# A change to a kernel

A Trainium2 kernel in raw Bass. Each change is traced through the code before it is run; then its result is given, and at the end why.

## The inputs

From the reference program:

~~~python
kernel_name = 'mk_adaln_d2_jaxref_r8_5e7a4c'
~~~

The reference program's inputs, by name, type and shape:

~~~text
L0_attn_x: float32 [8, 512, 128]
L0_attn_Wq: float32 [128, 1024]
L0_attn_Wk: float32 [128, 256]
L0_attn_Wv: float32 [128, 256]
L0_attn_Wo: float32 [1024, 128]
L0_ffn_w_gate: float32 [352, 128]
L0_ffn_w_up: float32 [352, 128]
L0_ffn_w_down: float32 [128, 352]
L0_c: float32 [8, 128]
L0_wmod: float32 [128, 768]
L1_attn_Wq: float32 [128, 128]
L1_attn_bq: float32 [128]
L1_attn_Wk: float32 [128, 128]
L1_attn_bk: float32 [128]
L1_attn_Wv: float32 [128, 128]
L1_attn_bv: float32 [128]
L1_attn_Wo: float32 [128, 128]
L1_attn_bo: float32 [128]
L1_attn_rel_bias_table: float32 [32, 16]
L1_attn_grep_W: float32 [8, 8]
L1_attn_grep_b: float32 [8]
L1_attn_grep_a: float32 [1, 16, 1, 1]
L1_ffn_w_gate: float32 [352, 128]
L1_ffn_w_up: float32 [352, 128]
L1_ffn_w_down: float32 [128, 352]
L1_c: float32 [8, 128]
L1_wmod: float32 [128, 768]
~~~

## The kernel

This version passes the check below. Parts that the changes do not touch are left out, as marked.

~~~python
from contextlib import ExitStack
import numpy as np
import concourse.bass as bass
from concourse import mybir
F32 = mybir.dt.float32
BF16 = mybir.dt.bfloat16
FP16 = mybir.dt.float16
I32 = mybir.dt.int32
ALU = mybir.AluOpType
ACT = mybir.ActivationFunctionType
X = mybir.AxisListType.X
B, L, D = 8, 512, 128
QT = L // 128
TILES = B * QT
H0, KV0, DH0 = 16, 4, 64
G0 = H0 // KV0
PAIRS = H0 // 2
LN_EPS = 1e-5
SHIFT = 1024.0
WSCALE = 1024.0
NR = 4
BLK, INNER = 16, 352
FW = 6 * D + INNER
def modulation(nc, ctx, sb, c, wmod, out_t, out_bc, ident, tag):
    with ExitStack() as ex:
        def tsb(name, shape, dt=F32):
            return ex.enter_context(nc.sbuf_tensor(f"{tag}_{name}", shape, dt))
        def psb(name, shape, dt=F32):
            return ex.enter_context(nc.psum_tensor(f"{tag}_{name}", shape, dt))
        def sem(name):
            return ex.enter_context(nc.semaphore(f"{tag}_{name}"))
        c_sb = tsb("c", [B, D])
        e_sb = tsb("e", [B, D])
        s_sb = tsb("s", [B, D])
        cT = tsb("cT", [D, B])
        cB = tsb("cB", [D, B, 128])
        w = tsb("w", [D, 6 * D])
        mag = tsb("mag", [128, B, D])
        sgn = tsb("sgn", [128, B, D])
        pT = psb("pT", [D, 512])
        pM = psb("pM", [128, 2, 512])
        loaded, exped, silu_ok, tr_ok, ct_ok = sem("loaded"), sem("exped"), sem("silu"), sem("tr"), sem("ct")
        mt_ok, bc_ok, bc_used, chain = sem("mt"), sem("bc"), sem("bcu"), sem("chain")
        block = ex.enter_context(nc.Block())
        @block.sync
        def _(sp):
            sp.dma_start(c_sb[:], c).then_inc(loaded, 16)
            sp.dma_start(w[:], wmod).then_inc(loaded, 16)
        @block.scalar
        def _(act):
            act.wait_ge(loaded, 32)
            nc.scalar.activation(e_sb[:], c_sb[:], ACT.Exp, scale=-1.0).then_inc(exped, 1)
            for b in range(B):
                act.wait_ge(bc_ok, b + 1)
                nc.scalar.activation(out_bc[:, b, :, :], pM[:, b % 2, :].rearrange("p (a d) -> p a d", d=D),
                                     ACT.Copy).then_inc(bc_used, 1)
        @block.tensor
        def _(pe):
            pe.wait_ge(silu_ok, 1)
            nc.tensor.transpose(pT[:, 0:B], s_sb[:], ident[0:B, 0:B]).then_inc(tr_ok, 1)
            pe.wait_ge(ct_ok, 2)
            for j in range(2):
                last = nc.tensor.matmul(pT[:, 64 + j * B:64 + (j + 1) * B], w[:, j * D:(j + 1) * D], cT[:],
                                        start=True, stop=True)
            last.then_inc(mt_ok, 1)
            for b in range(B):
                if b >= 2:
                    pe.wait_ge(bc_used, b - 1)
                nc.tensor.matmul(pM[:, b % 2, :], cB[:, b, :], w[:, 2 * D:6 * D],
                                 start=True, stop=True).then_inc(bc_ok, 1)
        @block.vector
        def _(dve):
            n = [0]
            def link(ins):
                n[0] += 1
                ins.then_inc(chain, 1)
                dve.wait_ge(chain, n[0])
            dve.wait_ge(exped, 1)
            link(nc.vector.tensor_scalar(e_sb[:], e_sb[:], 1.0, None, ALU.add))
            link(nc.vector.reciprocal(e_sb[:], e_sb[:]))
            nc.vector.tensor_tensor(s_sb[:], c_sb[:], e_sb[:], ALU.mult).then_inc(silu_ok, 1)
            dve.wait_ge(tr_ok, 1)
            nc.vector.tensor_copy(cT[:], pT[:, 0:B]).then_inc(ct_ok, 1)
            nc.vector.tensor_copy(cB[:], pT[:, 0:B].unsqueeze(2).to_broadcast([D, B, 128])).then_inc(ct_ok, 1)
            dve.wait_ge(mt_ok, 1)
            nc.vector.tensor_copy(out_t[:, 0, :], pT[:, 64:64 + B])
            nc.vector.tensor_scalar(out_t[:, 1, :], pT[:, 64 + B:64 + 2 * B], 1.0, None, ALU.add)
            dve.wait_ge(bc_used, B)
            nc.vector.tensor_scalar(out_bc[:, :, 2, :], out_bc[:, :, 2, :], 1.0, None, ALU.add)
            for g in (0, 3):
                link(nc.vector.tensor_scalar(sgn[:], out_bc[:, :, g, :], 0.0, 2.0, ALU.is_ge, ALU.mult))
                link(nc.vector.tensor_scalar(mag[:].bitcast(I32), out_bc[:, :, g, :].bitcast(I32), 0x7FFFFFFF, None,
                                             ALU.bitwise_and))
                link(nc.vector.tensor_scalar(mag[:], mag[:], 0.25, None, ALU.max))
                link(nc.vector.scalar_tensor_tensor(out=out_bc[:, :, g, :], in0=sgn[:], scalar=-1.0,
                                                    in1=mag[:], op0=ALU.add, op1=ALU.mult))
FIRST, LAST = -7, 66
LOOP_FROM, PERIOD, ROUNDS = 3, 16, 3
# ... lines 99 to 101 left out
        def pair(p):
            return 0 <= p < B * PAIRS
# ... lines 104 to 164 left out
def layer0_attention(nc, x_sb, modT, mod_bc, ident, ffn_w, dram):
# ... lines 166 to 177 left out
    with ExitStack() as ex:
        def sb(name, shape, dt=F32):
            return ex.enter_context(nc.sbuf_tensor(f"a0_{name}", shape, dt))
        def psb(name, shape, dt=F32):
            return ex.enter_context(nc.psum_tensor(f"a0_{name}", shape, dt))
        def sem(name):
            return ex.enter_context(nc.semaphore(f"a0_{name}"))
# ... lines 185 to 197 left out
        wo = sb("wo", [128, PAIRS, D])
# ... lines 199 to 222 left out
        wq = probs[:, 0, 0, :, :].rearrange("p h l -> p (h l)")
        wk = probs[:, 0, 1, 0, 0:KV0 * DH0]
        wv = probs[:, 0, 1, 0, KV0 * DH0:2 * KV0 * DH0]
        wmod = probs[:, 0, 2, :, :].rearrange("p h l -> p (h l)")[:, 0:6 * D]
        chosen = probs[0:B, 0, 3, :, :].rearrange("p h (b m) -> p (h b) m", m=128)
        c_sb, e_sb, s_sb = (probs[0:B, 1, 0, 0, k * D:(k + 1) * D] for k in range(3))
        mod8 = probs[0:B, 1, 1, 0, :].rearrange("p (k d) -> p k d", k=4)
        sgn, mag = (probs[0:B, 1, 2, k, 0:2 * D].rearrange("p (k d) -> p k d", k=2) for k in range(2))
        cT = probs[:, 1, 3, 0, 0:B]
# ... lines 232 to 240 left out
        ready, exped, silu_ok, tr_ok, ct_ok, mt_ok, m8_full = (
            sem(n) for n in ("ready", "exped", "silu", "tr", "ct", "mt", "m8f"))
        modT_ok, mod8_ok, chosen_ok, chain, f_quant = (sem(n) for n in ("modt", "mod8", "chosen", "chain", "fq"))
# ... lines 244 to 256 left out
        block = ex.enter_context(nc.Block())
        LO_DVE, LO_POOL = (2, 6), (0, 1, 3, 4, 5, 7)
        N_DVE, N_POOL = len(LO_DVE), len(LO_POOL)
# ... lines 260 to 552 left out
            def link(ins):
                n_link[0] += 1
                ins.then_inc(chain, 1)
                dve.wait_ge(chain, n_link[0])
# ... lines 557 to 695 left out
        def _(pool):
# ... lines 697 to 703 left out
            def item(t, it):
# ... lines 705 to 723 left out
                elif kind == "HL":
                    b = it[1]
                    t.jobs(free, job[("HT", b)], 1)
                    nc.gpsimd.tensor_tensor(hT_lo[:, b % 2, :], hT[:], hT_hi[:, b % 2, :],
                                            ALU.subtract).then_inc(ht_done, 1)
                elif kind == "L" and it[2] in LO_POOL:
                    p, i = it[1:]
# ... lines 731 to 733 left out
                    nc.gpsimd.tensor_tensor(p_lo[:, p % 2, kt, h, :], pr, pr.bitcast(BF16)[:, 1:2 * L:2],
                                            ALU.subtract).then_inc(lo_pool, 1)
                elif kind == "W":
                    b = it[1]
                    t.jobs(free, job[it], 1)
                    nc.gpsimd.tensor_tensor(x_seq(t, b), x_seq(t, b), yg[:], ALU.add).then_inc(x_done, 1)
            run(pool, item)
KB, NB = D // BLK, INNER // BLK
K_TILES = [(0, 128), (128, 128), (256, 96)]
EXPONENT = 0x7F800000
MAGIC = 1.5 * 2.0 ** 22
TIE_DOWN = 1.0 - 2.0 ** -23
TINY = 1e-12
CURVE = (2.0 ** 23 / (4.24 ** 2 - 2.12 ** 2)) ** 0.5
LIFT = float(round((2.0 ** 23 - (CURVE * 2.12) ** 2) / 2 ** 15) * 2 ** 15)
def ffn(nc, x_sb, mod_bc, ident, w_gu, w_dn, tag):
    with ExitStack() as ex:
        def sb(name, shape, dt=F32):
            return ex.enter_context(nc.sbuf_tensor(f"{tag}_{name}", shape, dt))
        def psb(name, shape):
            return ex.enter_context(nc.psum_tensor(f"{tag}_{name}", shape, F32))
        def sem(name):
            return ex.enter_context(nc.semaphore(f"{tag}_{name}"))
# ... lines 757 to 767 left out
        c1 = sb("c1", [128, QT * KB, BLK], BF16)
# ... lines 769 to 778 left out
        ps_h = psb("ps_h", [D, QT * 128])
# ... lines 780 to 786 left out
        block = ex.enter_context(nc.Block())
        def has(g):
            return 0 <= g < B
        STEPS = range(-2, B + 1)
        @block.tensor
        def _(pe):
            def gate_up(g, half):
                pe.wait_ge(hT_read, g + 1)
                if 2 * g + half >= 1:
                    pe.wait_ge(gu_read, 2 * g + half)
                for t in range(2):
                    for a in range(2):
                        last = nc.tensor.matmul(ps_gu[:, t, a, 0:INNER],
                                                hqT[:, (2 * half + t) * 128:(2 * half + t + 1) * 128],
                                                w_gu[:, a * INNER:(a + 1) * INNER], start=True, stop=True)
                last.then_inc(gu_full, 1)
            def turn(g, half):
                pe.wait_ge(q2_ok, g + 1)
                if 2 * g + half >= 1:
                    pe.wait_ge(t_read, 2 * g + half)
                for t in range(2):
                    n0 = (2 * half + t) * INNER
                    for k, (k0, rows) in enumerate(K_TILES):
                        dst = ps_t[0:rows, k // 2, (k % 2) * 256 + t * 128:(k % 2) * 256 + (t + 1) * 128]
                        last = nc.tensor.transpose(dst, q2[:].rearrange("p n k -> p (n k)")[:, n0 + k0:n0 + k0 + rows],
                                                   ident[:])
                last.then_inc(t_full, 1)
            def down(g, half):
                pe.wait_ge(t_read, 2 * g + half + 1)
                if half == 0 and g >= 1:
                    pe.wait_ge(y_read, g)
                for t in range(2):
                    for k, (k0, rows) in enumerate(K_TILES):
                        last = nc.tensor.matmul(ps_y[:, 2 * half + t, :], h2T[0:rows, k, t * 128:(t + 1) * 128],
                                                w_dn[0:rows, k, :], start=(k == 0), stop=(k == 2))
                last.then_inc(y_full, 1)
            for i in STEPS:
                if has(i):
                    gate_up(i, 1)
                if has(i - 1):
                    turn(i - 1, 0)
                    down(i - 1, 0)
                    turn(i - 1, 1)
                    down(i - 1, 1)
                if has(i + 1):
                    pe.wait_ge(q1_ok, i + 2)
                    if i + 1 >= 1:
                        pe.wait_ge(hT_read, i + 1)
                    for t in range(QT):
                        last = nc.tensor.transpose(ps_h[:, t * 128:(t + 1) * 128],
                                                   q1[:].rearrange("p n k -> p (n k)")[:, t * D:(t + 1) * D], ident[:])
                    last.then_inc(hT_full, 1)
                    gate_up(i + 1, 0)
        @block.scalar
        def _(act):
            def sigmoid(g, half):
                act.wait_ge(gu_full, 2 * g + half + 1)
                nc.scalar.activation(sig[:], ps_gu[:, :, 0, 0:INNER], ACT.Sigmoid).then_inc(sig_ok, 1)
            for i in STEPS:
                if has(i):
                    sigmoid(i, 1)
                if has(i + 1):
                    act.wait_ge(r1_ok, i + 2)
                    nc.scalar.activation(c1[:], r1[:], ACT.Square, scale=CURVE).then_inc(c1_ok, 1)
                if has(i - 1):
                    for half in range(2):
                        n = 2 * (i - 1) + half
                        act.wait_ge(t_full, n + 1)
                        if n >= 1:
                            act.wait_ge(y_full, n)
                        nc.scalar.activation(h2T[:, 0:2, :], ps_t[:, 0, :].rearrange("p (k c) -> p k c", k=2), ACT.Copy)
                        nc.scalar.activation(h2T[0:96, 2, :], ps_t[0:96, 1, 0:256], ACT.Copy).then_inc(t_read, 1)
                if has(i + 1):
                    act.wait_ge(hT_full, i + 2)
                    nc.scalar.activation(hqT[:], ps_h[:], ACT.Copy).then_inc(hT_read, 1)
                if has(i):
                    act.wait_ge(r2_ok, i + 1)
                    nc.scalar.activation(c2[:], r2[:], ACT.Square, scale=CURVE).then_inc(c2_ok, 1)
                if has(i + 1):
                    sigmoid(i + 1, 0)
                if has(i + 2):
                    act.wait_ge(rstd_ok, i + 3)
                    x = x_sb[:, QT * (i + 2):QT * (i + 3), :]
                    for t in range(QT):
                        nc.scalar.activation(xhat[:, t, :], x[:, t, :], ACT.Identity, bias=shift[:, t:t + 1],
                                             scale=rstd[:, t:t + 1]).then_inc(xhat_ok, 1)
        @block.vector
        def _(dve):
# ... lines 875 to 890 left out
            def negated_round(r, c):
                flat = "p n k -> p (n k)"
                rf, cf = r[:].rearrange(flat), c[:].rearrange(flat)
                nc.vector.scalar_tensor_tensor(out=rf, in0=cf, scalar=LIFT, in1=rf, op0=ALU.add, op1=ALU.add)
                nc.vector.drain()
                return nc.vector.scalar_tensor_tensor(out=rf, in0=cf, scalar=LIFT, in1=rf, op0=ALU.add,
                                                      op1=ALU.subtract)
            for i in STEPS:
# ... lines 899 to 912 left out
                if has(i + 1):
                    dve.wait_ge(c1_ok, i + 2)
                    negated_round(r1, c1).then_inc(n1_ok, 1)
                if has(i):
                    nc.vector.drain()
# ... lines 918 to 939 left out
        @block.gpsimd
        def _(pool):
            nc.gpsimd.memset(consts[:, 0, :], -0.5)
            nc.gpsimd.memset(consts[:, 1, :], LN_EPS)
            nc.gpsimd.memset(consts[:, 2, :], 0.0)
            nc.gpsimd.drain()
            for i in STEPS:
                if has(i - 1):
                    g = i - 1
                    pool.wait_ge(n2_ok, g + 1)
                    if g >= 1:
                        pool.wait_ge(t_full, 2 * g)
                    nc.gpsimd.tensor_tensor(q2[:], r2[:], s2[:, 1, :].unsqueeze(2).to_broadcast([128, QT * NB, BLK]),
                                            ALU.mult).then_inc(q2_ok, 1)
                if has(i + 1):
                    g = i + 1
                    pool.wait_ge(n1_ok, g + 1)
                    if g >= 1:
                        pool.wait_ge(hT_full, g)
                    nc.gpsimd.tensor_tensor(q1[:], r1[:], s1[:, 1, :].unsqueeze(2).to_broadcast([128, QT * KB, BLK]),
                                            ALU.mult).then_inc(q1_ok, 1)
                if has(i + 2):
                    g = i + 2
                    pool.wait_ge(agg, g + 1)
                    nc.gpsimd.tensor_tensor(veps[:], mv[:, :, 1], consts[:, 1, :], ALU.add)
                    nc.gpsimd.tensor_tensor(negm[:], consts[:, 2, :], mv[:, :, 0], ALU.subtract)
                    nc.gpsimd.drain()
                    if g >= 1:
                        pool.wait_ge(xhat_ok, QT * g)
                    nc.gpsimd.tensor_tensor(rstd[:], veps[:], consts[:, 0, :], ALU.pow)
                    nc.gpsimd.drain()
                    nc.gpsimd.tensor_tensor(shift[:], negm[:], rstd[:], ALU.mult).then_inc(rstd_ok, 1)
H1, DH1 = 16, 8
NBUCK = 32
NG = 2 * H1
NW = 3 * D + NG
HB = B // 2
def layer1_weights(nc, ex, mod_bc, ident, dram, tag, w_all, b_hl, wo_g, bo_hl, bias, grep_a):
    with ExitStack() as e2:
        def tsb(name, shape, dt=F32):
            return e2.enter_context(nc.sbuf_tensor(f"{tag}_{name}", shape, dt))
        w = tsb("w", [D, 4, D])
        gw = tsb("gw", [D, 8])
        gws = tsb("gws", [D, 2])
        gm = tsb("gm", [D, NG])
        mask = tsb("mask", [D, H1])
        bq = tsb("bq", [D, 1])
        gb = tsb("gb", [1, 8])
        gbs = tsb("gbs", [1, 2])
        bo = tsb("bo", [1, D])
        b_all = tsb("b_all", [1, NW])
        b_lo = tsb("b_lo", [1, NW], FP16)
        bo_g = tsb("bo_g", [1, B * D])
        bo_lo = tsb("bo_lo", [1, B * D], FP16)
        table = tsb("table", [128, NBUCK, H1])
        pt = e2.enter_context(nc.psum_tensor(f"{tag}_pt", [D, 512], F32))
        pg = e2.enter_context(nc.psum_tensor(f"{tag}_pg", [D, 512], F32))
        loaded, masked, turned, biased, b_hi_ok, lo_ok, moved = (
            e2.enter_context(nc.semaphore(f"{tag}_{n}"))
            for n in ("loaded", "masked", "turned", "biased", "bhi", "lo", "moved"))
        block = e2.enter_context(nc.Block())
        LOADS = 14
        scale = DH1 ** -0.5
        @block.sync
        def _(sp):
            loads = [(w[:, k, :], dram[n]) for k, n in enumerate(("wq", "wk", "wv", "wo"))]
            loads += [(mask[:], dram["mask"]), (bq[:], dram["bq"].rearrange("(p o) -> p o", o=1)),
                      (gb[:], dram["gb"].rearrange("(o n) -> o n", o=1)),
                      (table[:].rearrange("p n h -> p (n h)"),
                       dram["table"].rearrange("(o n) h -> o (n h)", o=1).to_broadcast([128, NBUCK * H1])),
                      (grep_a[:], dram["ga"].rearrange("a h b c -> a (h b c)").to_broadcast([128, H1])),
                      (bo[:], dram["bo"].rearrange("(o n) -> o n", o=1))]
            loads += [(b_all[:, k * D:(k + 1) * D], dram[n].rearrange("(o n) -> o n", o=1))
                      for k, n in enumerate(("bq", "bk", "bv"))]
            loads += [(gw[:], dram["gw"])]
            assert len(loads) == LOADS
            for dst, src in loads:
                sp.dma_start(dst, src).then_inc(loaded, 16)
            sp.wait_ge(lo_ok, 1)
            sp.dma_start(b_hl[1:2, :], b_lo[:]).then_inc(moved, 16)
            sp.dma_start(bo_hl[1:2, :], bo_lo[:]).then_inc(moved, 16)
            sp.wait_ge(moved, 32)
        @block.gpsimd
        def _(pool):
            pool.wait_ge(loaded, LOADS * 16)
            flat = bias[:].rearrange("p t s h -> p (t s) h")
            for rel in range(1 - B, B):
                row = -rel if rel <= 0 else NBUCK // 2 + rel
                n = B - abs(rel)
                first = rel if rel >= 0 else -rel * B
                nc.gpsimd.tensor_copy(flat[:, first:first + (n - 1) * (B + 1) + 1:B + 1, :],
                                      table[:, row:row + 1, :].to_broadcast([128, n, H1]))
        @block.vector
        def _(dve):
            dve.wait_ge(loaded, LOADS * 16)
            nc.vector.tensor_reduce(gws[:], gw[:].rearrange("p (c j) -> p c j", c=2), axis=X, op=ALU.add)
            nc.vector.tensor_reduce(gbs[:], gb[:].rearrange("p (c j) -> p c j", c=2), axis=X, op=ALU.add)
            nc.vector.drain()
            for c in range(2):
                last = nc.vector.tensor_scalar(gm[:, c * H1:(c + 1) * H1], mask[:], gws[:, c:c + 1], None, ALU.mult)
            last.then_inc(masked, 1)
            nc.vector.tensor_tensor(bo_g[:].rearrange("o (b d) -> o b d", d=D), mod_bc[0:1, :, 0, :],
                                    bo[:].unsqueeze(1).to_broadcast([1, B, D]), ALU.mult)
            dve.wait_ge(turned, 1)
            nc.vector.tensor_tensor(b_all[:, 3 * D:NW].rearrange("o (c h) -> o c h", c=2),
                                    pg[0:1, 64:64 + NG].rearrange("o (c h) -> o c h", c=2),
                                    gbs[:].unsqueeze(2).to_broadcast([1, 2, H1]), ALU.add)
            nc.vector.tensor_scalar(b_all[:, 0:D], b_all[:, 0:D], scale, None, ALU.mult)
            nc.vector.drain()
            nc.vector.tensor_copy(b_hl[0:1, :], b_all[:])
            nc.vector.tensor_copy(bo_hl[0:1, :], bo_g[:])
            nc.vector.drain()
            nc.vector.tensor_tensor(b_lo[:], b_all[:], b_hl[0:1, :], ALU.subtract)
            nc.vector.tensor_tensor(bo_lo[:], bo_g[:], bo_hl[0:1, :], ALU.subtract).then_inc(lo_ok, 1)
            nc.vector.tensor_copy(w_all[:, 3 * D:NW], pg[:, 0:NG])
            nc.vector.tensor_tensor(wo_g[:], pg[:, 2 * D:3 * D].unsqueeze(1).to_broadcast([D, B, D]),
                                    mod_bc[:, :, 0, :], ALU.mult)
        @block.scalar
        def _(act):
            act.wait_ge(turned, 1)
            nc.scalar.activation(w_all[:, 0:D], pt[:, 0:D], ACT.Copy, scale=scale)
            nc.scalar.activation(w_all[:, D:3 * D], pt[:, D:3 * D], ACT.Copy)
        @block.tensor
        def _(pe):
            pe.wait_ge(masked, 1)
            for k in range(3):
                nc.tensor.transpose(pt[:, k * D:(k + 1) * D], w[:, k, :], ident[:])
            nc.tensor.transpose(pg[:, 2 * D:3 * D], w[:, 3, :], ident[:])
            nc.tensor.matmul(pg[:, 0:NG], w[:, 0, :], gm[:], start=True, stop=True)
            nc.tensor.matmul(pg[0:1, 64:64 + NG], bq[:], gm[:], start=True, stop=True).then_inc(turned, 1)
def layer1_attention(nc, x_sb, modT, mod_bc, ident, dram):
    tag = "a1"
    with ExitStack() as ex:
        def sb(name, shape, dt=F32):
            return ex.enter_context(nc.sbuf_tensor(f"{tag}_{name}", shape, dt))
        def psb(name, shape):
            return ex.enter_context(nc.psum_tensor(f"{tag}_{name}", shape, F32))
        def sem(name):
            return ex.enter_context(nc.semaphore(f"{tag}_{name}"))
        w_all = sb("w_all", [D, NW])
        b_hl = sb("b_hl", [2, NW], FP16)
        wo_g = sb("wo_g", [D, B, D])
        bo_hl = sb("bo_hl", [2, B * D], FP16)
        ones = sb("ones", [2, 128], FP16)
        bias = sb("bias", [128, B, B, H1])
        grep_a = sb("grep_a", [128, H1])
        layer1_weights(nc, ex, mod_bc, ident, dram, tag, w_all, b_hl, wo_g, bo_hl, bias, grep_a)
# ... lines 1087 to 1119 left out
        block = ex.enter_context(nc.Block())
        def has(r):
            return 0 <= r < QT
        job = {}
        def number(*key):
            job[key] = len(job)
# ... lines 1126 to 1140 left out
        def bank_of(*key):
            return ps_r[:, job[key] % 2, :]
# ... lines 1143 to 1409 left out
def program(nc, t, out):
    with ExitStack() as ex:
        def sb(name, shape, dt=F32):
            return ex.enter_context(nc.sbuf_tensor(name, shape, dt))
        x_sb = sb("x_sb", [128, TILES, D])
        ident = sb("ident", [128, 128])
        modT = sb("modT", [D, 2, B])
        mod_bc = sb("mod_bc", [128, B, 4, D])
        ffn_w = [(sb(f"w_gu{f}", [D, 2 * INNER]), sb(f"w_dn{f}", [128, 3, D])) for f in range(2)]
# ... lines 1419 to 1422 left out
        ffn(nc, x_sb, mod_bc, ident, *ffn_w[0], "f0")
        modulation(nc, ex, sb, t["c1"], t["wmod1"], modT, mod_bc, ident, "m1")
        layer1_attention(nc, x_sb, modT, mod_bc, ident, dict(
            wq=t["wq1"], wk=t["wk1"], wv=t["wv1"], wo=t["wo1"], bq=t["bq1"], bk=t["bk1"], bv=t["bv1"], bo=t["bo1"],
            table=t["table"], gw=t["gw"], gb=t["gb"], ga=t["ga"], mask=t["mask"]))
        ffn(nc, x_sb, mod_bc, ident, *ffn_w[1], "f1")
        with ExitStack() as e2:
            stored = e2.enter_context(nc.semaphore("stored"))
            block = e2.enter_context(nc.Block())
            @block.sync
            def _(sp):
                sp.dma_start(out.rearrange("b (t p) d -> p (b t) d", p=128), x_sb[:]).then_inc(stored, 16)
                sp.wait_ge(stored, 16)
NAMES = {
    "x": "L0_attn_x", "wq0": "L0_attn_Wq", "wk0": "L0_attn_Wk", "wv0": "L0_attn_Wv", "wo0": "L0_attn_Wo",
# ... lines 1438 to 1443 left out
def tables():
# ... lines 1445 to 1447 left out
    cos = np.tile(np.cos(emb).T, (2, 1)).astype(np.float32) / np.float32(WSCALE)
    sin = np.sin(emb).T.astype(np.float32) / np.float32(WSCALE)
    sin[:DH0 // 2] *= -1
    sin = np.tile(sin, (2, 1))
    return {"ident": np.eye(128, dtype=np.float32), "cos": cos, "sin": sin,
            "mask": np.repeat(np.eye(H1, dtype=np.float32), DH1, axis=0)}
def kernel(**inputs):
# ... lines 1455 to 1458 left out
    arrays["gw"] = np.ascontiguousarray(np.tile(arrays["gw"].T, (H1, 1)))
    arrays.update(tables())
    args = {k: nc.dram_tensor(f"in_{k}", a.shape, mybir.dt.from_np(a.dtype), kind="ExternalInput").ap()
            for k, a in arrays.items()}
    out = nc.dram_tensor("out_x", (B, L, D), F32, kind="ExternalOutput").ap()
# ... lines 1464 to 1467 left out
~~~

## The check

Each version is built for the chip and then run in the instruction-level simulator with its race detector on. The run must end, and the outputs must be finite and agree with the reference within bounds. A version can fail by a data race, a semaphore race, a deadlock, NaN or inf, wrong values, a read of memory that it has not written, or a refusal by the build. The simulator fills memory that was never written with NaN and refuses most reads of bytes that still belong to an earlier tile.

## Change 1, to the kernel above

~~~diff
--- before.py
+++ after.py
@@ -19,81 +19,13 @@
 SHIFT = 1024.0
 WSCALE = 1024.0
 NR = 4
+H1, DH1 = 16, 8
+NBUCK = 32
+NG = 2 * H1
+NW = 3 * D + NG
+HB = B // 2
 BLK, INNER = 16, 352
 FW = 6 * D + INNER
-def modulation(nc, ctx, sb, c, wmod, out_t, out_bc, ident, tag):
-    with ExitStack() as ex:
-        def tsb(name, shape, dt=F32):
-            return ex.enter_context(nc.sbuf_tensor(f"{tag}_{name}", shape, dt))
-        def psb(name, shape, dt=F32):
-            return ex.enter_context(nc.psum_tensor(f"{tag}_{name}", shape, dt))
-        def sem(name):
-            return ex.enter_context(nc.semaphore(f"{tag}_{name}"))
-        c_sb = tsb("c", [B, D])
-        e_sb = tsb("e", [B, D])
-        s_sb = tsb("s", [B, D])
-        cT = tsb("cT", [D, B])
-        cB = tsb("cB", [D, B, 128])
-        w = tsb("w", [D, 6 * D])
-        mag = tsb("mag", [128, B, D])
-        sgn = tsb("sgn", [128, B, D])
-        pT = psb("pT", [D, 512])
-        pM = psb("pM", [128, 2, 512])
-        loaded, exped, silu_ok, tr_ok, ct_ok = sem("loaded"), sem("exped"), sem("silu"), sem("tr"), sem("ct")
-        mt_ok, bc_ok, bc_used, chain = sem("mt"), sem("bc"), sem("bcu"), sem("chain")
-        block = ex.enter_context(nc.Block())
-        @block.sync
-        def _(sp):
-            sp.dma_start(c_sb[:], c).then_inc(loaded, 16)
-            sp.dma_start(w[:], wmod).then_inc(loaded, 16)
-        @block.scalar
-        def _(act):
-            act.wait_ge(loaded, 32)
-            nc.scalar.activation(e_sb[:], c_sb[:], ACT.Exp, scale=-1.0).then_inc(exped, 1)
-            for b in range(B):
-                act.wait_ge(bc_ok, b + 1)
-                nc.scalar.activation(out_bc[:, b, :, :], pM[:, b % 2, :].rearrange("p (a d) -> p a d", d=D),
-                                     ACT.Copy).then_inc(bc_used, 1)
-        @block.tensor
-        def _(pe):
-            pe.wait_ge(silu_ok, 1)
-            nc.tensor.transpose(pT[:, 0:B], s_sb[:], ident[0:B, 0:B]).then_inc(tr_ok, 1)
-            pe.wait_ge(ct_ok, 2)
-            for j in range(2):
-                last = nc.tensor.matmul(pT[:, 64 + j * B:64 + (j + 1) * B], w[:, j * D:(j + 1) * D], cT[:],
-                                        start=True, stop=True)
-            last.then_inc(mt_ok, 1)
-            for b in range(B):
-                if b >= 2:
-                    pe.wait_ge(bc_used, b - 1)
-                nc.tensor.matmul(pM[:, b % 2, :], cB[:, b, :], w[:, 2 * D:6 * D],
-                                 start=True, stop=True).then_inc(bc_ok, 1)
-        @block.vector
-        def _(dve):
-            n = [0]
-            def link(ins):
-                n[0] += 1
-                ins.then_inc(chain, 1)
-                dve.wait_ge(chain, n[0])
-            dve.wait_ge(exped, 1)
-            link(nc.vector.tensor_scalar(e_sb[:], e_sb[:], 1.0, None, ALU.add))
-            link(nc.vector.reciprocal(e_sb[:], e_sb[:]))
-            nc.vector.tensor_tensor(s_sb[:], c_sb[:], e_sb[:], ALU.mult).then_inc(silu_ok, 1)
-            dve.wait_ge(tr_ok, 1)
-            nc.vector.tensor_copy(cT[:], pT[:, 0:B]).then_inc(ct_ok, 1)
-            nc.vector.tensor_copy(cB[:], pT[:, 0:B].unsqueeze(2).to_broadcast([D, B, 128])).then_inc(ct_ok, 1)
-            dve.wait_ge(mt_ok, 1)
-            nc.vector.tensor_copy(out_t[:, 0, :], pT[:, 64:64 + B])
-            nc.vector.tensor_scalar(out_t[:, 1, :], pT[:, 64 + B:64 + 2 * B], 1.0, None, ALU.add)
-            dve.wait_ge(bc_used, B)
-            nc.vector.tensor_scalar(out_bc[:, :, 2, :], out_bc[:, :, 2, :], 1.0, None, ALU.add)
-            for g in (0, 3):
-                link(nc.vector.tensor_scalar(sgn[:], out_bc[:, :, g, :], 0.0, 2.0, ALU.is_ge, ALU.mult))
-                link(nc.vector.tensor_scalar(mag[:].bitcast(I32), out_bc[:, :, g, :].bitcast(I32), 0x7FFFFFFF, None,
-                                             ALU.bitwise_and))
-                link(nc.vector.tensor_scalar(mag[:], mag[:], 0.25, None, ALU.max))
-                link(nc.vector.scalar_tensor_tensor(out=out_bc[:, :, g, :], in0=sgn[:], scalar=-1.0,
-                                                    in1=mag[:], op0=ALU.add, op1=ALU.mult))
 FIRST, LAST = -7, 66
 LOOP_FROM, PERIOD, ROUNDS = 3, 16, 3
 def pipeline():
@@ -746,7 +678,7 @@
 TINY = 1e-12
 CURVE = (2.0 ** 23 / (4.24 ** 2 - 2.12 ** 2)) ** 0.5
 LIFT = float(round((2.0 ** 23 - (CURVE * 2.12) ** 2) / 2 ** 15) * 2 ** 15)
-def ffn(nc, x_sb, mod_bc, ident, w_gu, w_dn, tag):
+def ffn(nc, x_sb, mod_bc, ident, w_gu, w_dn, tag, nxt=None):
     with ExitStack() as ex:
         def sb(name, shape, dt=F32):
             return ex.enter_context(nc.sbuf_tensor(f"{tag}_{name}", shape, dt))
@@ -788,6 +720,57 @@
         def has(g):
             return 0 <= g < B
         STEPS = range(-2, B + 1)
+        if nxt is not None:
+            dram1, modT, mod_bc1, w_all, b_hl, wo_g, bo_hl, bias, grep_a = nxt
+            c_n, sg, s_n, bo8, bo_g = (sb(n, [B, D]) for n in ("c_n", "sg", "s_n", "bo8", "bo_g"))
+            bo_hi8, bo_lo8 = sb("bo_hi8", [B, D], FP16), sb("bo_lo8", [B, D], FP16)
+            cT, wmod, m8 = sb("cT", [D, B]), sb("wmod", [D, 6 * D]), sb("m8", [B, 4, D])
+            sgn, mag, chosen = sb("sgn", [B, 2, D]), sb("mag", [B, 2, D]), sb("chosen", [B, B, 128])
+            w4, wo_t = sb("w4", [D, 4, D]), sb("wo_t", [D, D])
+            gw, gws, gm, mask = sb("gw", [D, 8]), sb("gws", [D, 2]), sb("gm", [D, NG]), sb("mask", [D, H1])
+            bq, one = sb("bq", [D, 1]), sb("one", [D, 1])
+            gb, gbs, pg_row = sb("gb", [1, 8]), sb("gbs", [1, 2]), sb("pg_row", [1, NG])
+            b_all, b_lo = sb("b_all", [1, NW]), sb("b_lo", [1, NW], FP16)
+            table = sb("table", [128, NBUCK, H1])
+            (n_loaded, sg_ok, silu_ok, cT_ok, gws_ok, gm_ok, m8_raw, m8_ok, bc_ok, wo_t_ok, b_ok, b_hi_ok, b_lo_ok,
+             bo_g_ok, bo_hi_ok, bo_lo_ok, p_full, p_read, moved, one_ok) = (
+                sem(n) for n in ("nld sg silu cT gws gm m8r m8 bc wot b bhi blo bog bohi bolo pf pr moved one").split())
+            q_scale = DH1 ** -0.5
+            LOADS = 16
+            prepared = {(0, "A"): ("cT",), (1, "B"): ("modT",), (1, "C"): ("m8",), (1, "A"): ("qkv",),
+                        (2, "B"): ("gates",), (2, "A"): ("bc", 0)}
+            for b in range(1, B):
+                prepared[3 + (b - 1) // 3, "BCA"[(b - 1) % 3]] = ("bc", b)
+            number = {}
+            for i in STEPS:
+                for place in "BCA":
+                    if (i, place) in prepared:
+                        number[i, place] = len(number)
+        else:
+            prepared, number = {}, {}
+        if nxt is not None:
+            @block.sync
+            def _(sp):
+                loads = [(c_n[:], dram1["c"]), (wmod[:], dram1["wmod"])]
+                loads += [(w4[:, k, :], dram1[n]) for k, n in enumerate(("wq", "wk", "wv", "wo"))]
+                loads += [(mask[:], dram1["mask"]), (bq[:], dram1["bq"].rearrange("(p o) -> p o", o=1)),
+                          (gb[:], dram1["gb"].rearrange("(o n) -> o n", o=1)), (gw[:], dram1["gw"]),
+                          (table[:].rearrange("p n h -> p (n h)"),
+                           dram1["table"].rearrange("(o n) h -> o (n h)", o=1).to_broadcast([128, NBUCK * H1])),
+                          (grep_a[:], dram1["ga"].rearrange("a h b c -> a (h b c)").to_broadcast([128, H1])),
+                          (bo8[:], dram1["bo"].rearrange("(o n) -> o n", o=1).to_broadcast([B, D]))]
+                loads += [(b_all[:, k * D:(k + 1) * D], dram1[n].rearrange("(o n) -> o n", o=1))
+                          for k, n in enumerate(("bq", "bk", "bv"))]
+                assert len(loads) == LOADS
+                for dst, src in loads:
+                    sp.dma_start(dst, src).then_inc(n_loaded, 16)
+                sp.wait_ge(b_lo_ok, 1)
+                sp.dma_start(b_hl[1:2, :], b_lo[:]).then_inc(moved, 16)
+                sp.wait_ge(bo_hi_ok, 1)
+                sp.dma_start(bo_hl[0:1, :].rearrange("o (b d) -> o b d", d=D), bo_hi8[:]).then_inc(moved, 16)
+                sp.wait_ge(bo_lo_ok, 1)
+                sp.dma_start(bo_hl[1:2, :].rearrange("o (b d) -> o b d", d=D), bo_lo8[:]).then_inc(moved, 16)
+                sp.wait_ge(moved, 48)
         @block.tensor
         def _(pe):
             def gate_up(g, half):
@@ -820,15 +803,49 @@
                         last = nc.tensor.matmul(ps_y[:, 2 * half + t, :], h2T[0:rows, k, t * 128:(t + 1) * 128],
                                                 w_dn[0:rows, k, :], start=(k == 0), stop=(k == 2))
                 last.then_inc(y_full, 1)
+            def prepare(i, place):
+                what = prepared.get((i, place))
+                if what is None:
+                    return
+                n = number[i, place]
+                if n >= 1:
+                    pe.wait_ge(p_read, n)
+                if what[0] == "cT":
+                    pe.wait_ge(silu_ok, 1)
+                    last = nc.tensor.transpose(ps_h[:, 0:B], s_n[:], ident[0:B, 0:B])
+                elif what[0] == "modT":
+                    for j in range(2):
+                        last = nc.tensor.matmul(ps_h[:, j * B:(j + 1) * B], wmod[:, j * D:(j + 1) * D], cT[:],
+                                                start=True, stop=True)
+                elif what[0] == "m8":
+                    last = nc.tensor.matmul(ps_h[0:B, :], cT[:], wmod[:, 2 * D:6 * D], start=True, stop=True)
+                elif what[0] == "qkv":
+                    for k in range(3):
+                        last = nc.tensor.transpose(ps_h[:, k * D:(k + 1) * D], w4[:, k, :], ident[:])
+                elif what[0] == "gates":
+                    pe.wait_ge(gm_ok, 1)
+                    nc.tensor.transpose(ps_h[:, 2 * D:3 * D], w4[:, 3, :], ident[:])
+                    nc.tensor.matmul(ps_h[:, 0:NG], w4[:, 0, :], gm[:], start=True, stop=True)
+                    last = nc.tensor.matmul(ps_h[0:1, 64:64 + NG], bq[:], gm[:], start=True, stop=True)
+                else:
+                    pe.wait_ge(m8_ok, 1)
+                    last = nc.tensor.matmul(ps_h[:], chosen[:, what[1], :], m8[:].rearrange("p k d -> p (k d)"),
+                                            start=True, stop=True)
+                last.then_inc(p_full, 1)
             for i in STEPS:
                 if has(i):
                     gate_up(i, 1)
+                prepare(i, "B")
                 if has(i - 1):
                     turn(i - 1, 0)
                     down(i - 1, 0)
                     turn(i - 1, 1)
                     down(i - 1, 1)
+                prepare(i, "C")
                 if has(i + 1):
+                    ahead = sum(k <= (i, "B") or k[0] == i and k[1] == "C" for k in number)
+                    if ahead:
+                        pe.wait_ge(p_read, ahead)
                     pe.wait_ge(q1_ok, i + 2)
                     if i + 1 >= 1:
                         pe.wait_ge(hT_read, i + 1)
@@ -837,14 +854,56 @@
                                                    q1[:].rearrange("p n k -> p (n k)")[:, t * D:(t + 1) * D], ident[:])
                     last.then_inc(hT_full, 1)
                     gate_up(i + 1, 0)
+                    prepare(i, "A")
         @block.scalar
         def _(act):
             def sigmoid(g, half):
                 act.wait_ge(gu_full, 2 * g + half + 1)
                 nc.scalar.activation(sig[:], ps_gu[:, :, 0, 0:INNER], ACT.Sigmoid).then_inc(sig_ok, 1)
+            def prepare(i, place):
+                what = prepared.get((i, place))
+                if what is None:
+                    return
+                act.wait_ge(p_full, number[i, place] + 1)
+                if what[0] == "cT":
+                    nc.scalar.activation(cT[:], ps_h[:, 0:B], ACT.Copy).then_inc(p_read, 1)
+                elif what[0] == "modT":
+                    nc.scalar.activation(modT[:, 0, :], ps_h[:, 0:B], ACT.Copy)
+                    act.wait_ge(one_ok, 1)
+                    nc.scalar.activation(modT[:, 1, :], ps_h[:, B:2 * B], ACT.Identity, bias=one[:], scale=1.0
+                                         ).then_inc(p_read, 1)
+                elif what[0] == "m8":
+                    nc.scalar.activation(m8[:].rearrange("p k d -> p (k d)"), ps_h[0:B, :], ACT.Copy
+                                         ).then_inc(m8_raw, 1)
+                    act.wait_ge(m8_raw, 1)
+                    nc.scalar.drain().then_inc(p_read, 1)
+                elif what[0] == "qkv":
+                    nc.scalar.activation(w_all[:, 0:D], ps_h[:, 0:D], ACT.Copy, scale=q_scale)
+                    nc.scalar.activation(w_all[:, D:3 * D], ps_h[:, D:3 * D], ACT.Copy).then_inc(p_read, 1)
+                    act.wait_ge(gws_ok, 1)
+                    for c in range(2):
+                        last = nc.scalar.activation(gm[:, c * H1:(c + 1) * H1], mask[:], ACT.Copy,
+                                                    scale=gws[:, c:c + 1])
+                    last.then_inc(gm_ok, 1)
+                elif what[0] == "gates":
+                    nc.scalar.activation(w_all[:, 3 * D:NW], ps_h[:, 0:NG], ACT.Copy)
+                    nc.scalar.activation(wo_t[:], ps_h[:, 2 * D:3 * D], ACT.Copy).then_inc(wo_t_ok, 1)
+                    nc.scalar.activation(b_all[:, 0:D], b_all[:, 0:D], ACT.Copy, scale=q_scale)
+                    nc.scalar.activation(pg_row[:], ps_h[0:1, 64:64 + NG], ACT.Copy).then_inc(p_read, 1)
+                else:
+                    b = what[1]
+                    nc.scalar.activation(mod_bc1[:, b, :, :].rearrange("p k d -> p (k d)"), ps_h[:], ACT.Copy
+                                         ).then_inc(p_read, 1)
+                    if b == 1:
+                        act.wait_ge(b_ok, 1)
+                        nc.scalar.activation(b_hl[0:1, :], b_all[:], ACT.Copy).then_inc(b_hi_ok, 1)
+                    if b == 4:
+                        act.wait_ge(bo_g_ok, 1)
+                        nc.scalar.activation(bo_hi8[:], bo_g[:], ACT.Copy).then_inc(bo_hi_ok, 1)
             for i in STEPS:
                 if has(i):
                     sigmoid(i, 1)
+                prepare(i, "B")
                 if has(i + 1):
                     act.wait_ge(r1_ok, i + 2)
                     nc.scalar.activation(c1[:], r1[:], ACT.Square, scale=CURVE).then_inc(c1_ok, 1)
@@ -856,6 +915,7 @@
                             act.wait_ge(y_full, n)
                         nc.scalar.activation(h2T[:, 0:2, :], ps_t[:, 0, :].rearrange("p (k c) -> p k c", k=2), ACT.Copy)
                         nc.scalar.activation(h2T[0:96, 2, :], ps_t[0:96, 1, 0:256], ACT.Copy).then_inc(t_read, 1)
+                prepare(i, "C")
                 if has(i + 1):
                     act.wait_ge(hT_full, i + 2)
                     nc.scalar.activation(hqT[:], ps_h[:], ACT.Copy).then_inc(hT_read, 1)
@@ -864,6 +924,10 @@
                     nc.scalar.activation(c2[:], r2[:], ACT.Square, scale=CURVE).then_inc(c2_ok, 1)
                 if has(i + 1):
                     sigmoid(i + 1, 0)
+                prepare(i, "A")
+                if nxt is not None and i == -1:
+                    act.wait_ge(n_loaded, LOADS * 16)
+                    nc.scalar.activation(sg[:], c_n[:], ACT.Sigmoid).then_inc(sg_ok, 1)
                 if has(i + 2):
                     act.wait_ge(rstd_ok, i + 3)
                     x = x_sb[:, QT * (i + 2):QT * (i + 3), :]
@@ -913,6 +977,23 @@
                 if has(i + 1):
                     dve.wait_ge(c1_ok, i + 2)
                     negated_round(r1, c1).then_inc(n1_ok, 1)
+                if nxt is not None and i == 0:
+                    dve.wait_ge(n_loaded, LOADS * 16)
+                    nc.vector.tensor_reduce(gws[:], gw[:].rearrange("p (c j) -> p c j", c=2), axis=X, op=ALU.add)
+                    nc.vector.tensor_reduce(gbs[:], gb[:].rearrange("p (c j) -> p c j", c=2), axis=X, op=ALU.add
+                                            ).then_inc(gws_ok, 1)
+                if nxt is not None and i == 2:
+                    gates = m8[:, 0:4:3, :]
+                    dve.wait_ge(m8_raw, 1)
+                    nc.vector.tensor_scalar(m8[:, 2, :], m8[:, 2, :], 1.0, None, ALU.add)
+                    nc.vector.tensor_scalar(sgn[:], gates, 0.0, 2.0, ALU.is_ge, ALU.mult)
+                    nc.vector.tensor_scalar(mag[:].bitcast(I32), gates.bitcast(I32), 0x7FFFFFFF, None,
+                                            ALU.bitwise_and)
+                    nc.vector.drain()
+                    nc.vector.tensor_scalar(mag[:], mag[:], 0.25, None, ALU.max)
+                    nc.vector.drain()
+                    nc.vector.scalar_tensor_tensor(out=gates, in0=sgn[:], scalar=-1.0, in1=mag[:], op0=ALU.add,
+                                                   op1=ALU.mult).then_inc(m8_ok, 1)
                 if has(i):
                     nc.vector.drain()
                     if i >= 1:
@@ -969,105 +1050,39 @@
                     nc.gpsimd.tensor_tensor(rstd[:], veps[:], consts[:, 0, :], ALU.pow)
                     nc.gpsimd.drain()
                     nc.gpsimd.tensor_tensor(shift[:], negm[:], rstd[:], ALU.mult).then_inc(rstd_ok, 1)
-H1, DH1 = 16, 8
-NBUCK = 32
-NG = 2 * H1
-NW = 3 * D + NG
-HB = B // 2
-def layer1_weights(nc, ex, mod_bc, ident, dram, tag, w_all, b_hl, wo_g, bo_hl, bias, grep_a):
-    with ExitStack() as e2:
-        def tsb(name, shape, dt=F32):
-            return e2.enter_context(nc.sbuf_tensor(f"{tag}_{name}", shape, dt))
-        w = tsb("w", [D, 4, D])
-        gw = tsb("gw", [D, 8])
-        gws = tsb("gws", [D, 2])
-        gm = tsb("gm", [D, NG])
-        mask = tsb("mask", [D, H1])
-        bq = tsb("bq", [D, 1])
-        gb = tsb("gb", [1, 8])
-        gbs = tsb("gbs", [1, 2])
-        bo = tsb("bo", [1, D])
-        b_all = tsb("b_all", [1, NW])
-        b_lo = tsb("b_lo", [1, NW], FP16)
-        bo_g = tsb("bo_g", [1, B * D])
-        bo_lo = tsb("bo_lo", [1, B * D], FP16)
-        table = tsb("table", [128, NBUCK, H1])
-        pt = e2.enter_context(nc.psum_tensor(f"{tag}_pt", [D, 512], F32))
-        pg = e2.enter_context(nc.psum_tensor(f"{tag}_pg", [D, 512], F32))
-        loaded, masked, turned, biased, b_hi_ok, lo_ok, moved = (
-            e2.enter_context(nc.semaphore(f"{tag}_{n}"))
-            for n in ("loaded", "masked", "turned", "biased", "bhi", "lo", "moved"))
-        block = e2.enter_context(nc.Block())
-        LOADS = 14
-        scale = DH1 ** -0.5
-        @block.sync
-        def _(sp):
-            loads = [(w[:, k, :], dram[n]) for k, n in enumerate(("wq", "wk", "wv", "wo"))]
-            loads += [(mask[:], dram["mask"]), (bq[:], dram["bq"].rearrange("(p o) -> p o", o=1)),
-                      (gb[:], dram["gb"].rearrange("(o n) -> o n", o=1)),
-                      (table[:].rearrange("p n h -> p (n h)"),
-                       dram["table"].rearrange("(o n) h -> o (n h)", o=1).to_broadcast([128, NBUCK * H1])),
-                      (grep_a[:], dram["ga"].rearrange("a h b c -> a (h b c)").to_broadcast([128, H1])),
-                      (bo[:], dram["bo"].rearrange("(o n) -> o n", o=1))]
-            loads += [(b_all[:, k * D:(k + 1) * D], dram[n].rearrange("(o n) -> o n", o=1))
-                      for k, n in enumerate(("bq", "bk", "bv"))]
-            loads += [(gw[:], dram["gw"])]
-            assert len(loads) == LOADS
-            for dst, src in loads:
-                sp.dma_start(dst, src).then_inc(loaded, 16)
-            sp.wait_ge(lo_ok, 1)
-            sp.dma_start(b_hl[1:2, :], b_lo[:]).then_inc(moved, 16)
-            sp.dma_start(bo_hl[1:2, :], bo_lo[:]).then_inc(moved, 16)
-            sp.wait_ge(moved, 32)
-        @block.gpsimd
-        def _(pool):
-            pool.wait_ge(loaded, LOADS * 16)
-            flat = bias[:].rearrange("p t s h -> p (t s) h")
-            for rel in range(1 - B, B):
-                row = -rel if rel <= 0 else NBUCK // 2 + rel
-                n = B - abs(rel)
-                first = rel if rel >= 0 else -rel * B
-                nc.gpsimd.tensor_copy(flat[:, first:first + (n - 1) * (B + 1) + 1:B + 1, :],
-                                      table[:, row:row + 1, :].to_broadcast([128, n, H1]))
-        @block.vector
-        def _(dve):
-            dve.wait_ge(loaded, LOADS * 16)
-            nc.vector.tensor_reduce(gws[:], gw[:].rearrange("p (c j) -> p c j", c=2), axis=X, op=ALU.add)
-            nc.vector.tensor_reduce(gbs[:], gb[:].rearrange("p (c j) -> p c j", c=2), axis=X, op=ALU.add)
-            nc.vector.drain()
-            for c in range(2):
-                last = nc.vector.tensor_scalar(gm[:, c * H1:(c + 1) * H1], mask[:], gws[:, c:c + 1], None, ALU.mult)
-            last.then_inc(masked, 1)
-            nc.vector.tensor_tensor(bo_g[:].rearrange("o (b d) -> o b d", d=D), mod_bc[0:1, :, 0, :],
-                                    bo[:].unsqueeze(1).to_broadcast([1, B, D]), ALU.mult)
-            dve.wait_ge(turned, 1)
-            nc.vector.tensor_tensor(b_all[:, 3 * D:NW].rearrange("o (c h) -> o c h", c=2),
-                                    pg[0:1, 64:64 + NG].rearrange("o (c h) -> o c h", c=2),
-                                    gbs[:].unsqueeze(2).to_broadcast([1, 2, H1]), ALU.add)
-            nc.vector.tensor_scalar(b_all[:, 0:D], b_all[:, 0:D], scale, None, ALU.mult)
-            nc.vector.drain()
-            nc.vector.tensor_copy(b_hl[0:1, :], b_all[:])
-            nc.vector.tensor_copy(bo_hl[0:1, :], bo_g[:])
-            nc.vector.drain()
-            nc.vector.tensor_tensor(b_lo[:], b_all[:], b_hl[0:1, :], ALU.subtract)
-            nc.vector.tensor_tensor(bo_lo[:], bo_g[:], bo_hl[0:1, :], ALU.subtract).then_inc(lo_ok, 1)
-            nc.vector.tensor_copy(w_all[:, 3 * D:NW], pg[:, 0:NG])
-            nc.vector.tensor_tensor(wo_g[:], pg[:, 2 * D:3 * D].unsqueeze(1).to_broadcast([D, B, D]),
-                                    mod_bc[:, :, 0, :], ALU.mult)
-        @block.scalar
-        def _(act):
-            act.wait_ge(turned, 1)
-            nc.scalar.activation(w_all[:, 0:D], pt[:, 0:D], ACT.Copy, scale=scale)
-            nc.scalar.activation(w_all[:, D:3 * D], pt[:, D:3 * D], ACT.Copy)
-        @block.tensor
-        def _(pe):
-            pe.wait_ge(masked, 1)
-            for k in range(3):
-                nc.tensor.transpose(pt[:, k * D:(k + 1) * D], w[:, k, :], ident[:])
-            nc.tensor.transpose(pg[:, 2 * D:3 * D], w[:, 3, :], ident[:])
-            nc.tensor.matmul(pg[:, 0:NG], w[:, 0, :], gm[:], start=True, stop=True)
-            nc.tensor.matmul(pg[0:1, 64:64 + NG], bq[:], gm[:], start=True, stop=True).then_inc(turned, 1)
-def layer1_attention(nc, x_sb, modT, mod_bc, ident, dram):
+                if nxt is None:
+                    continue
+                if i == -1:
+                    pool.wait_ge(sg_ok, 1)
+                    nc.gpsimd.tensor_tensor(s_n[:], c_n[:], sg[:], ALU.mult).then_inc(silu_ok, 1)
+                    nc.gpsimd.memset(one[:], 1.0).then_inc(one_ok, 1)
+                    nc.gpsimd.drain()
+                    nc.gpsimd.tensor_copy(chosen[:], ident[0:B, 0:B].unsqueeze(2).to_broadcast([B, B, 128]))
+                if 0 <= i < 3:
+                    flat = bias[:].rearrange("p t s h -> p (t s) h")
+                    for rel in range(1 - B + 5 * i, 6 - B + 5 * i):
+                        row = -rel if rel <= 0 else NBUCK // 2 + rel
+                        n = B - abs(rel)
+                        first = rel if rel >= 0 else -rel * B
+                        nc.gpsimd.tensor_copy(flat[:, first:first + (n - 1) * (B + 1) + 1:B + 1, :],
+                                              table[:, row:row + 1, :].to_broadcast([128, n, H1]))
+                if i == 3:
+                    pool.wait_ge(wo_t_ok, 1)
+                    pool.wait_ge(p_read, number[2, "B"] + 1)
+                    nc.gpsimd.tensor_tensor(b_all[:, 3 * D:NW].rearrange("o (c h) -> o c h", c=2),
+                                            pg_row[:].rearrange("o (c h) -> o c h", c=2),
+                                            gbs[:].unsqueeze(2).to_broadcast([1, 2, H1]), ALU.add).then_inc(b_ok, 1)
+                    pool.wait_ge(b_hi_ok, 1)
+                    nc.gpsimd.tensor_tensor(b_lo[:], b_all[:], b_hl[0:1, :], ALU.subtract).then_inc(b_lo_ok, 1)
+                    pool.wait_ge(m8_ok, 1)
+                    nc.gpsimd.tensor_tensor(bo_g[:], m8[:, 0, :], bo8[:], ALU.mult).then_inc(bo_g_ok, 1)
+                    pool.wait_ge(bo_hi_ok, 1)
+                    nc.gpsimd.tensor_tensor(bo_lo8[:], bo_g[:], bo_hi8[:], ALU.subtract).then_inc(bo_lo_ok, 1)
+                if i == 6:
+                    pool.wait_ge(p_read, len(number))
+                    nc.gpsimd.tensor_tensor(wo_g[:], wo_t[:].unsqueeze(1).to_broadcast([D, B, D]),
+                                            mod_bc1[:, :, 0, :], ALU.mult)
+def layer1_attention(nc, x_sb, modT, ident, w_all, b_hl, wo_g, bo_hl, bias, grep_a):
     tag = "a1"
     with ExitStack() as ex:
         def sb(name, shape, dt=F32):
@@ -1076,14 +1091,7 @@
             return ex.enter_context(nc.psum_tensor(f"{tag}_{name}", shape, F32))
         def sem(name):
             return ex.enter_context(nc.semaphore(f"{tag}_{name}"))
-        w_all = sb("w_all", [D, NW])
-        b_hl = sb("b_hl", [2, NW], FP16)
-        wo_g = sb("wo_g", [D, B, D])
-        bo_hl = sb("bo_hl", [2, B * D], FP16)
         ones = sb("ones", [2, 128], FP16)
-        bias = sb("bias", [128, B, B, H1])
-        grep_a = sb("grep_a", [128, H1])
-        layer1_weights(nc, ex, mod_bc, ident, dram, tag, w_all, b_hl, wo_g, bo_hl, bias, grep_a)
         stats = sb("stats", [128, 2, B, 6])
         mv = sb("mv", [128, 2, B, 2])
         veps = sb("veps", [128, B])
@@ -1420,12 +1428,20 @@
             x=t["x"], ident=t["ident"], c=t["c0"], wmod=t["wmod0"], wq=t["wq0"], wk=t["wk0"], wv=t["wv0"],
             wo=t["wo0"], cos=t["cos"], sin=t["sin"],
             ffn=[(t["wg0"], t["wu0"], t["wd0"]), (t["wg1"], t["wu1"], t["wd1"])]))
-        ffn(nc, x_sb, mod_bc, ident, *ffn_w[0], "f0")
-        modulation(nc, ex, sb, t["c1"], t["wmod1"], modT, mod_bc, ident, "m1")
-        layer1_attention(nc, x_sb, modT, mod_bc, ident, dict(
-            wq=t["wq1"], wk=t["wk1"], wv=t["wv1"], wo=t["wo1"], bq=t["bq1"], bk=t["bk1"], bv=t["bv1"], bo=t["bo1"],
-            table=t["table"], gw=t["gw"], gb=t["gb"], ga=t["ga"], mask=t["mask"]))
-        ffn(nc, x_sb, mod_bc, ident, *ffn_w[1], "f1")
+        mod_bc1 = sb("mod_bc1", [128, B, 4, D])
+        w_all = sb("w_all", [D, NW])
+        b_hl = sb("b_hl", [2, NW], FP16)
+        wo_g = sb("wo_g", [D, B, D])
+        bo_hl = sb("bo_hl", [2, B * D], FP16)
+        bias = sb("bias", [128, B, B, H1])
+        grep_a = sb("grep_a", [128, H1])
+        dram1 = dict(c=t["c1"], wmod=t["wmod1"], wq=t["wq1"], wk=t["wk1"], wv=t["wv1"], wo=t["wo1"], bq=t["bq1"],
+                     bk=t["bk1"], bv=t["bv1"], bo=t["bo1"], table=t["table"], gw=t["gw"], gb=t["gb"], ga=t["ga"],
+                     mask=t["mask"])
+        ffn(nc, x_sb, mod_bc, ident, *ffn_w[0], "f0",
+            (dram1, modT, mod_bc1, w_all, b_hl, wo_g, bo_hl, bias, grep_a))
+        layer1_attention(nc, x_sb, modT, ident, w_all, b_hl, wo_g, bo_hl, bias, grep_a)
+        ffn(nc, x_sb, mod_bc1, ident, *ffn_w[1], "f1")
         with ExitStack() as e2:
             stored = e2.enter_context(nc.semaphore("stored"))
             block = e2.enter_context(nc.Block())
~~~

### Trace

1. The hunks, in order.
- Constants `H1 … HB` move up. `modulation` is removed, and with it its c, w, pT, pM buffers and nine semaphores.
- `ffn` gains `nxt=None`. With `nxt`, new SBUF buffers, 20 semaphores, the `prepared` and `number` dicts, and a sync block with 16 loads and 3 moves.
- PE: `prepare`, called at places B, C, A, using the `ps_h` bank, `p_full` and `p_read`; a new wait on `p_read` with count `ahead` before the hT transposes.
- ACT: matching `prepare` evacuations, plus a Sigmoid into `sg` at i = -1.
- DVE: gws/gbs reduces at i = 0, the m8 clamp at i = 2.
- Pool: s_n, one, chosen at i = -1; bias in i = 0..2; b and bo halves at i = 3; wo_g at i = 6.
- `layer1_weights` is removed; `layer1_attention` takes the buffers as arguments. `program` allocates them and `mod_bc1`, and the second `ffn` reads `mod_bc1`.

2. Constants and unpacking. The name string splits into nld, sg, silu, cT, gws, gm, m8r, m8, bc, wot (10) and b, bhi, blo, bog, bohi, bolo, pf, pr, moved, one (10). The target tuple has 20 names, so it unpacks. Loads: 2 + 4 + 4 (mask, bq, gb, gw) + table + ga + bo8 + 3 = 16, matching `LOADS = 16`.

3. The schedule dicts. `prepared` has (0,A) cT, (1,B) modT, (1,C) m8, (1,A) qkv, (2,B) gates, (2,A) bc0, then b = 1..7 at (3,B), (3,C), (3,A), (4,B), (4,C), (4,A), (5,B). `number` is filled with places in order "BCA": (0,A)=0, (1,B)=1, (1,C)=2, (1,A)=3, (2,B)=4, (2,A)=5, (3,B)=6, up to (5,B)=12. All 13 entries exist before any engine body is traced, because the dict is filled right after `STEPS`.

4. The PE queue by hand.
- i = -2: has(-2), has(-3), has(-1) are all false; no entry. Nothing is issued.
- i = -1: has(0) is true. `ahead` sums `k <= (-1, "B") or k[0] == -1 and k[1] == "C"`; every key has k[0] >= 0, so ahead = 0 and no wait. `q1_ok` 1, transposes of group 0, `hT_full` = 1, `gate_up(0, 0)`; `prepare(-1, "A")` returns.
- i = 0: `gate_up(0, 1)`; `prepare(0, "B")` has no entry; has(-1) is false; `prepare(0, "C")` has no entry. Then has(1) is true and `ahead` is formed.

5. What is `ahead` at i = 0? The sum runs over all keys. Key (0,"A") against (0,"B"): Python compares the tuples element by element, 0 equals 0, then "A" <= "B" is true as strings. Thus (0,"A") counts. (1,…) and later are greater in the first element and their k[0] is not 0. So ahead = 1, and PE executes `pe.wait_ge(p_read, 1)`. The place order used to number is B, C, A, but the string order puts A first: the count includes the present step's A, which PE issues later in that same step.

6. Can `p_read` reach 1 by other means? Its increments are in ACT's `prepare` branches only; the sync, DVE and Pool lines printed here do not increment it. The first one ACT meets is at (0,"A"): `act.wait_ge(p_full, number[i, place] + 1)`, i.e. p_full >= 1. `p_full` is incremented only by `last.then_inc(p_full, 1)` in PE's `prepare`, and PE's first call that gets past `what is None` is `prepare(i, "A")` at i = 0. That line stands after the wait, after the transposes and after `gate_up(1, 0)`. PE's waits are met in its stream's order, so that call is never issued.

7. Does ACT even get to its own place? At i = 0 ACT does `sigmoid(0, 1)` (gu_full 2, given by PE's `gate_up(0, 1)`), finds no B entry, squares c1 for group 1, then `act.wait_ge(hT_full, 2)`. `hT_full` 2 comes from the transposes of group 1 behind PE's stuck wait. So ACT stops there, before `prepare(0, "A")`. Both engines wait for ever: PE for p_read 1, ACT for hT_full 2.

8. Would a starting value rescue it? `p_read` is a fresh semaphore from `sem("pr")`, and nothing printed presets it. The wait does not depend on timing or on the hidden lines of the DVE body, which write r1, r2 and their own semaphores.

9. Same formula at later steps: at i = 1, (0,A), (1,A), (1,B) by order and (1,C) by the second clause give 4, while only 3 precede on PE. At i = 2 the sum is 6 where 5 precede. Steps 3 and 4 have the same excess by one; step 5 gives 13 correctly, since (5,A) is absent. The fault would recur, but step 0 meets it first.

10. Anything earlier? Work that runs before the stall: the 16 loads; ACT's Sigmoid after `n_loaded` 256; Pool's `s_n` after `sg_ok`, `one`, `chosen`; DVE's reduces after `n_loaded`. `wait_ge(n_loaded, LOADS * 16)` needs the whole total, so the shared semaphore is safe against partial completions. Pool's reads of `table` at i = 0 follow `sg_ok`, which ACT raises after that wait. `gws` has a reader only in the qkv branch, never reached. No unordered pair shows in this prefix.

11. Build legality of new operands: Pool's operands s_n, c_n, sg, chosen, ident, bias, table, pg_row, wo_t, mod_bc1 are all SBUF, as GpSimd requires. PSUM reads are on ACT. `m8` matmul output is `ps_h[0:B, :]`, 512 fp32, one bank of 2 KiB. The m8 clamp's `gates` is SBUF with fp32 bytes under an I32 view. The space total cannot be formed, as ffn and layer 1 allocations are partly left out; the visible additions in ffn are tens of KiB at most with chosen 4 KiB, wmod 3 KiB, m8, w4 and table 2 KiB each.

12. Removed blocks: `modulation` and `layer1_weights` took their own loads and waits with them; their successors sit in the same ffn block, so layer 1 reads them after that block ends. No earlier fault arises here.

13. Weighing. The `ahead` count at i = 0 is a certain self-wait on PE on every schedule: `pe.wait_ge(p_read, 1)` precedes the only instruction chain that can raise `p_read`. It is met in the second group of the first ffn, ahead of any of the new arithmetic reaching an output. The forecast is a deadlock.

Verdict before the run: it deadlocks (chance of passing: 2 in 100).

### Result

The version deadlocked.

~~~text
DeadlockException: Deadlock detected!
simulate(): machine quiescent with 19 timeline(s) still parked — deadlock:
  core 0 I-10343: parked on SemWait { wait: SyncWait { sync_type: semaphore, id: 190, ant_name: Some("f0_blo"), wait_mode: sem_ge_imm, wait_value: Some(1), wait_reg: None }, receive_overhead_ns: 0 }
  core 0 I-10369: parked on SemWait { wait: SyncWait { sync_type: semaphore, id: 195, ant_name: Some("f0_pr"), wait_mode: sem_ge_imm, wait_value: Some(1), wait_reg: None }, receive_overhead_ns: 12 }
  core 0 I-10811: parked on SemWait { wait: SyncWait { sync_type: semaphore, id: 165, ant_name: Some("f0_htf"), wait_mode: sem_ge_imm, wait_value: Some(2), wait_reg: None }, receive_overhead_ns: 8 }
[cut]
~~~

## Trying a fix

Steps 4 to 7 found it: PE is parked on f0_pr at 1, and f0_htf at 2 matches ACT's wait. f0_blo at 1 is sync's. The rest is cut. Another ACT-Pool wait cycle, at b == 1 (b_ok against n1_ok 5), needs mending too.

~~~diff
--- before.py
+++ after.py
@@ -844,5 +844,5 @@
                 prepare(i, "C")
                 if has(i + 1):
-                    ahead = sum(k <= (i, "B") or k[0] == i and k[1] == "C" for k in number)
+                    ahead = sum(k[0] < i or k[0] == i and k[1] in "BC" for k in number)
                     if ahead:
                         pe.wait_ge(p_read, ahead)
@@ -895,5 +895,5 @@
                     nc.scalar.activation(mod_bc1[:, b, :, :].rearrange("p k d -> p (k d)"), ps_h[:], ACT.Copy
                                          ).then_inc(p_read, 1)
-                    if b == 1:
+                    if b == 3:
                         act.wait_ge(b_ok, 1)
                         nc.scalar.activation(b_hl[0:1, :], b_all[:], ACT.Copy).then_inc(b_hi_ok, 1)
~~~

The count becomes 0, 3, 5 at steps 0 to 2, matching PE's issued jobs. At step 3, ACT would wait for b_ok before c1_ok 5, while Pool needs n1_ok 5 before raising b_ok. Job 3 at (3,"A") follows c1_ok 5, so that cycle opens. Left-out DVE waits likely allow Pool to reach b_ok; they, and the arithmetic never yet reached, are the remaining risk. Chance of passing: 80 in 100.

The patched version passed the check.

The run confirms that the two edits together let the program end with agreeing outputs; neither was tested alone, and the patched version was not run on a chip. The patch cures the fault. Counting places B and C guards every issued `ps_h` job. Moving the first bias half from b == 1 to b == 3 gives up only its earlier slot; (3, "C"), b == 2, also follows the Square. The forecast guessed at DVE's left-out waits.

## Why change 1 failed

An engine's wait may count only increments that can arrive without a later instruction of its own stream. The rule comes from the code, and the first run bears it out. Before the change `modulation` and `layer1_weights` ran in blocks of their own, and the `ffn` PE stream had no `p_read` wait.

The second cycle, shown by the code but by no run of its own, has the same rule across three engines. At (3, "B") ACT would wait for `b_ok` before it squares `c1` for group 4. DVE needs that Square for `n1_ok` 5, and Pool waits for `n1_ok` 5 before it raises `b_ok`. A side job's wait must stand after whatever its producer needs from the waiting engine.

A chip would hang too: the cycle is in the code's own semaphore waits.

The trace in hindsight. Steps 5 to 7 decided the case and hold. The recurrence in step 9 recounts correctly (4 against 3 at i = 1, 6 against 5 at i = 2), and the new count in the patched version removes it. The trace missed the second cycle at i = 3, through ACT's `b_ok` wait and Pool's `n1_ok` wait, which no run shows alone. The space sum in step 11 was left open because of left-out lines; the build accepted it.

To carry over. When a change computes a semaphore target by counting scheduled items, evaluate the count at each trip, the first one first, and compare it with the increments that can arrive without an instruction that stands after the wait in the waiting engine's own stream. Check that tuple or string order matches the issue order. Then follow each new wait between side jobs back through its producer's earlier waits, since a first deadlock can hide a second.
